# A change to a kernel

A Trainium2 kernel in Tile for eight cores. Each change is traced through the code before it is run; then its result is given, and at the end why.

## The inputs

The reference program's inputs, by name, type and shape, before any split over the cores:

~~~text
x: bfloat16 [2708, 128]
adj: bfloat16 [2708, 2708]
L0_gnn_embed: bfloat16 [128, 128]
L0_gnn_layer: bfloat16 [256, 128]
L0_gnn_embed_bias: bfloat16 [128]
L0_gnn_layer_bias: bfloat16 [128]
L1_gnn_msg_w: bfloat16 [128, 256]
L1_gnn_msg_b: bfloat16 [128]
L1_gnn_upd_w: bfloat16 [128, 256]
L1_gnn_upd_b: bfloat16 [128]
L1_gnn_ln_w: bfloat16 [128]
L1_gnn_ln_b: bfloat16 [128]
L2_gnn_weights: bfloat16 [128, 128]
L3_gnn_W_self: bfloat16 [128, 128]
L3_gnn_W_neigh: bfloat16 [128, 128]
~~~

## The kernel

This version passes the check below. Parts that the changes do not touch are left out, as marked.

~~~python
import concourse.bass as bass
from concourse import mybir
ACT = mybir.ActivationFunctionType
ALU = mybir.AluOpType
BF = mybir.dt.bfloat16
F32 = mybir.dt.float32
U16 = mybir.dt.uint16
I32 = mybir.dt.int32
N = 2708
D = 128
P = 114
T = 3
R = P * T
PAIR = 677
OFF = PAIR - R
DUP = R - OFF
HP = P // 2
HC = HP * T
EPS = 1e-7
MAXT = 1.0 - 1e-6
LN_EPS = 1e-5
GROUPS = [list(range(8))]
ITEMS = 255
LEV = 4
OVA = ITEMS - 2 * P
OVB = ITEMS - P
OV = OVA + OVB
PIECES = ((0, OVA), (OVA, OVA + P), (OVA + P, OV))
SOURCES = ((0, 0, P), (0, P, P), (1, 0, P), (0, 2 * P, OVA), (1, P, P), (1, 2 * P, OVA))
def input_shard_spec():
    rows = ("core_a", "core_b")
    return {"adj": (rows, None), "x": (rows, None)}
def kernel(tc, ins, outs):
    nc = tc.nc
    out = outs[0]
    V, S, G, PE = nc.vector, nc.scalar, nc.gpsimd, nc.tensor
    with tc.sbuf_pool(name="c", bufs=1) as cp, tc.sbuf_pool(name="w", bufs=2) as wp, tc.psum_pool(
        name="tp", bufs=2
    ) as tps, tc.psum_pool(name="mm", bufs=3) as mps, tc.psum_pool(name="ac", bufs=1) as aps, tc.tile_pool(
        name="dr", bufs=1, space=bass.MemoryType.DRAM
    ) as dp:
        def sb(shape, dt, name):
            return cp.tile(shape, dt, name=name)
        def ps(p, *shape):
            tl = mps.tile([D, 512], F32, name="mmps")
            n = 1
            for s in shape:
                n *= s
            v = tl[0:p, 0:n]
            if len(shape) == 2:
                v = v.rearrange("p (a b) -> p a b", a=shape[0])
            elif len(shape) == 3:
                v = v.rearrange("p (a b c) -> p a b c", a=shape[0], b=shape[1])
            return v
        def small(name, w=T):
            return wp.tile([P, w], F32, name=name)
        def tt(o, a, b, op):
            V.tensor_tensor(o, a, b, op=op)
        with tc.manual_schedule(engines={mybir.EngineType.DVE, mybir.EngineType.Activation}):
            pid = nc.sync.partition_id()
            off = nc.sync.snap((pid % 2) * OFF)
            x_bf = sb([P, T, D], BF, "x_bf")
            nc.sync.dma_start(out=x_bf[:], in_=ins["x"][bass.ds(off, R), :].rearrange("(p t) d -> p t d", t=T))
            adjs = sb([P, T, N], BF, "adjs")
            adjv = ins["adj"][bass.ds(off, R), :].rearrange("(p t) j -> p t j", t=T)
            for t in range(T):
                nc.sync.dma_start(out=adjs[:, t, :], in_=adjv[:, t, :])
# ... lines 68 to 70 left out
            b0, b1, updb, lnw, lnb = [vecs[:, i, :] for i in range(5)]
            nc.scalar.dma_start(out=b0, in_=ins["L0_gnn_embed_bias"][:].unsqueeze(0).to_broadcast([D, D]))
            S.preload_act_table_set("natural_log_exp_and_others")
            layer = sb([D, 2, D + 1], BF, "layer")
            nc.sync.dma_start(out=layer[:, :, 0:D], in_=ins["L0_gnn_layer"][:, :].rearrange("(h d) o -> d h o", h=2))
            nc.sync.dma_start(out=b1, in_=ins["L0_gnn_layer_bias"][:].unsqueeze(0).to_broadcast([D, D]))
# ... lines 77 to 84 left out
            w2 = sb([D, D], BF, "w2")
            nc.sync.dma_start(out=w2[:], in_=ins["L2_gnn_weights"][:, :])
            wself = sb([D, D], BF, "wself")
            nc.sync.dma_start(out=wself[:], in_=ins["L3_gnn_W_self"][:, :])
            wngh = sb([D, D], BF, "wngh")
            nc.sync.dma_start(out=wngh[:], in_=ins["L3_gnn_W_neigh"][:, :])
            ident = sb([D, D], BF, "ident")
            G.memset(ident[:], 1.0)
# ... lines 93 to 106 stand in the diff
                while q and us > 0:
# ... lines 108 to 147 stand in the diff
                    V.tensor_scalar(c[:, t, :], src[:, t, :], mv[:, t, 0:1], 0.0, op0=ALU.subtract, op1=ALU.max)
                for t in range(T):
                    V.tensor_scalar(h[:, t, :], c[:, t, :], rstd[:, t : t + 1], None, op0=ALU.mult)
                return h
            def transpose_rows(h, name):
                hT = sb([D, R], BF, name)
                pt = tps.tile([D, 1024], BF, name="tpp")
                for t in range(T):
# ... lines 156 to 230 stand in the diff
                        cc.remote_dma_broadcast_einops(d[:], s, remote_sem=cc.sems[i], repeat="R p f -> S p R f")
# ... lines 232 to 272 stand in the diff
                pt = tps.tile([D, 1024], BF, name="tpp")
                for e in range(na * nt):
                    a, t = a0 + e // nt, t0 + e % nt
                    j0 = PAIR * a + OFF * b
                    PE.transpose(pt[0:P, e * P : (e + 1) * P], adjs[:, it, j0 + t : j0 + R : T], ident[0:P, 0:P])
                o = ajv[:, a0 : a0 + na, b, t0 : t0 + nt, it * P : (it + 1) * P]
                i_ = pt[0:P, 0 : na * nt * P].rearrange("p (a t r) -> p a t r", a=na, t=nt)
                c = 0 if t0 == 0 else 1
                if dve and b == 0:
                    V.tensor_copy(o, i_)
                elif dve:
                    V.tensor_scalar(o, i_, dmask[:, c : c + 1], None, op0=ALU.mult)
                else:
                    S.activation(o, i_, ACT.Copy, scale=dmask[:, c : c + 1] if b else 1.0)
            for it in range(T):
# ... lines 288 to 294 stand in the diff
                S.activation(sjunk[:], h0[:, t, :], ACT.Square, accum_out=ss0[:, t : t + 1])
            junk = sb([D, D], F32, "junk")
            y2 = sb([P, 2], F32, "y2")
            ebf = sb([D, 3], F32, "ebf")
# ... lines 299 to 354 stand in the diff
            hls = sb([P, T, D], F32, "hls")
            S.copy(hls[:], hl)
            for i in range(2):
                V.scalar_tensor_tensor(junk[:], layer[:, i, 0:D], 1.0, b1, op0=ALU.mult, op1=ALU.mult, accum_out=ebf[:, 1 + i : 2 + i])
            V.tensor_copy(layer[:, :, D], ebf[:, 1:3])
            V.scalar_tensor_tensor(junk[0:P], b1[0:P], 1.0, b1[0:P], op0=ALU.mult, op1=ALU.mult, accum_out=y2[:, 1:2])
            hh = small("hh")
            for t in range(T):
                S.activation(sjunk[:], hls[:, t, :], ACT.Square, accum_out=hh[:, t : t + 1])
            xr = sb([P, T, D], F32, "xr")
            S.copy(xr[:], x_bf[:])
# ... lines 366 to 368 left out
            PE.transpose(pt[:, 0:D], msgw[:, 0:D], ident[:])
            PE.transpose(pt[:, D : 2 * D], msgw[:, D : 2 * D], ident[:])
            PE.transpose(pt[:, 2 * D : 3 * D], updw[:, 0:D], ident[:])
            S.copy(wsT[:], pt[:, 0:D].rearrange("k (c f) -> k f c", f=2))
            for g in range(2):
                S.copy(wdT[:, :, g, :], pt[:, D : 2 * D].rearrange("k (c f) -> k f c", f=2))
            u1T = sb([D, D], BF, "u1T")
            S.copy(u1T[:], pt[:, 2 * D : 3 * D])
            u2r = sb([D, 2, 2, 64], BF, "u2r")
            for g in range(2):
                G.tensor_copy(u2r[:, :, g, :], updw[:, D : 2 * D].rearrange("o (c f) -> o f c", f=2))
            pt = tps.tile([D, 1024], BF, name="tpp")
            for f in range(2):
                PE.transpose(pt[:, f * D : (f + 1) * D], u2r[:, f].rearrange("o g c -> o (g c)"), ident[:])
            for g in range(2):
                S.copy(u2D[64 * g : 64 * g + 64, :, g, :], pt[64 * g : 64 * g + 64, 0 : 2 * D].rearrange("k (f o) -> k f o", f=2))
            mb = sb([1, 2, 64], BF, "mb")
            S.copy(mb[:], mrow[:].rearrange("o (c f) -> o f c", f=2))
            updz = sb([1, 3, D], BF, "updz")
            G.memset(updz[:], 0.0)
            S.copy(updz[:, 0, :], updb[0:1, :])
            upd2 = sb([1, 2, D], BF, "upd2")
            for i in range(2):
                S.copy(upd2[:, i, :], updb[0:1, :])
            dat = sb([P, 3, T, 2, 16], BF, "dat")
            hl32 = sb([P, 2, T * 2 * 16], I32, "hl32")
            fl = sb([P, 2, LEV - 1, T], BF, "fl")
            flf = fl[:].rearrange("p h l t -> p (h l t)")
            tot = sb([P, 2, NF], F32, "tot")
            inc = sb([P, 2, NF], F32, "inc")
            pos = sb([P, 2 * NF], F32, "pos")
            pm = sb([P, 2, LEV - 1, T, OV], BF, "pm")
            pmf = pm[:].rearrange("p h l t v -> p (h l t) v")
            psm = sb([P, 2, T, OV], BF, "psm")
            ovd = sb([P, 3, 3, 2, 4], BF, "ovd")
            ptr = sb([P, 3, 2, T, P], BF, "ptr")
            lw = sb([P, NS, 2, 2, 16, 4], BF, "lw")
            wsc = sb([P, NS, 2, 4, 2], BF, "wsc")
# ... lines 407 to 412 stand in the diff
            st = {}
            def src_of(s):
                n = SOURCES[s][2]
                return dat[:, :, s, :, 0:4] if s < T else ovd[0:n, s - T]
            def p_split():
                bflat = best[:].rearrange("p t h k -> p (t h k)")
                bi = bflat.bitcast(I32)
                bu = bflat.bitcast(U16).rearrange("p (n c) -> p n c", c=2)
                V.tensor_copy(dat[:, 2].rearrange("p t h k -> p (t h k)"), bu[:, :, 1].bitcast(BF))
                V.tensor_scalar(hl32[:, 0, :], bi, 0x7C0, None, op0=ALU.bitwise_and)
                V.tensor_scalar(hl32[:, 1, :], bi, 0x3F, None, op0=ALU.bitwise_and)
                for h in range(2):
                    V.tensor_scalar(fl[:, h], dat[:, 2, :, h, 4:16:4].rearrange("p t l -> p l t"), 0.0, None, op0=ALU.is_gt)
                V.tensor_copy(dat[:, 0:2].rearrange("p c t h k -> p (c t h k)"), hl32[:].rearrange("p c n -> p (c n)"))
                cps = ps(P, 2, 2 * NF)
                PE.matmul(cps[:, 1, :], ones[0:P, 0:P], flf)
                PE.matmul(cps[:, 0, :], lstr[:], flf)
# ... lines 430 to 432 left out
            def weights(s):
                g, m0, n = SOURCES[s]
                G.tensor_copy(wsc[0:n, s], src_of(s)[:, 2].unsqueeze(3).to_broadcast([n, 2, 4, 2]))
                nc.sync.dma_start(
                    out=scr[:, g, m0 : m0 + n, :].rearrange("h m e -> m h e"),
                    in_=wsc[0:n, s].rearrange("p h k f -> p h (k f)"),
                )
                if s in (1, 2, 3, 5):
                    lo = 0 if s == 1 else m0
                    lo = P if s == 5 else lo
# ... lines 443 to 465 left out
            def p_ov(i):
                lo, hi = PIECES[i]
# ... lines 468 to 473 left out
            def p_ovd(i):
                lo, hi = PIECES[i]
# ... lines 476 to 486 left out
            def p_idx():
                ipsb = ps(D, 2, 64)
                for g in range(2):
                    mine = [s for s, src in enumerate(SOURCES) if src[0] == g]
                    for h in range(2):
                        for i, s in enumerate(mine):
                            n = SOURCES[s][2]
                            for c in range(2):
                                PE.matmul(
                                    ipsb[64 * g : 64 * g + 64, h, :],
                                    lw[0:n, s, h, c].rearrange("p g k -> p (g k)"),
                                    rst[0:n, s, :],
# ... lines 499 to 504 left out
            fillers.append((1.0, p_split))
            for s in range(T):
                fillers.append((0.27, lambda s=s: p_lw(s)))
            fillers.append((0.8, p_pos))
            for c in range(2 * NF):
                fillers.append((0.17, lambda c=c: p_pm(c)))
            def p_mid():
                for i in range(3):
                    p_ov(i)
                p_psm()
            fillers.append((0.0, p_mid))
            for i in range(3):
                fillers.append((0.36, lambda i=i: (p_ovd(i), p_lw(T + i))))
# ... lines 518 to 529 stand in the diff
                PE.matmul(vx[:, 1, t : t + 1], h0T[:, t * P : (t + 1) * P], layer[:, 0, D : D + 1])
            for t in range(T):
                PE.matmul(vx[:, 2, t : t + 1], vT[:, t * P : (t + 1) * P], layer[:, 1, D : D + 1])
# ... lines 533 to 572 stand in the diff
            dl = [sb([D, HC, 2], BF, f"dl{h}") for h in range(2)]
            for h in range(2):
                dps = ps(D, 2, HC)
                for f in range(2):
                    PE.matmul(dps[:, f, :], wdT[:, f].rearrange("k g c -> k (g c)"), h1v[:, HP * h : HP * (h + 1), :])
                (V.tensor_copy if h == 0 else S.copy)(dl[h][:].rearrange("p n f -> p f n"), dps)
            tab = [sb([D, 8, 2 * HC], BF, f"tab{h}") for h in range(2)]
            gather_rows(tab, [d[:].rearrange("p n f -> p (n f)") for d in dl])
            sita = sb([D, P, 4, 2], BF, "sita")
            sitb = [sb([D, ITEMS - P, 4, 2], BF, f"sitb{h}") for h in range(2)]
            def spread(o, i_, n):
                S.copy(o.rearrange("p m k f -> p m (k f)").rearrange("p m (k f) -> p m k f", f=2), i_.rearrange("p f m -> p m f").unsqueeze(2).to_broadcast([D, n, 4, 2]))
            sps = ps(D, 2, P)
            for f in range(2):
                for g in range(2):
                    o = sps[64 * g : 64 * g + 64, f, :]
                    PE.matmul(o, mb[:, f, :], ones[0:1, 0:P], start=True, stop=False)
                    PE.matmul(o, wsT[:, f, :], h1T[:, 2 * P * g : 2 * P * g + P], start=False, stop=True)
# ... lines 591 to 606 stand in the diff
            hov = ps(D, 2, OV)
            for h in range(2):
                for t in range(T):
                    PE.matmul(hov[:, h, :], h1[:, t, :], psm[:, h, t, :], start=(t == 0), stop=(t == T - 1))
            hovs = sb([D, 2, OV], BF, "hovs")
            V.tensor_copy(hovs[:], hov)
            nb_ = ITEMS - P
            for h in range(2):
                sps = ps(D, 2, nb_)
                for f in range(2):
                    for g in range(2):
                        o = sps[64 * g : 64 * g + 64, f, :]
                        n0_ = P if g == 0 else 0
                        PE.matmul(o, mb[:, f, :], ones[0:1, 0:nb_], start=True, stop=False)
                        if g == 0:
                            PE.matmul(o[:, 0:P], wsT[:, f, :], h1T[:, P : 2 * P], start=False, stop=False)
                        PE.matmul(o[:, n0_:nb_], wsT[:, f, :], hovs[:, h, OVA * g : OVA + OVB * g], start=False, stop=True)
                spread(sitb[h][:], sps, nb_)
            S.preload_act_table_set("gelu_and_others")
            for i, (lo, hi) in enumerate(PIECES):
                pt = tps.tile([D, 1024], BF, name="tpp")
                for n in range(2 * T):
                    PE.transpose(pt[0 : hi - lo, n * P : (n + 1) * P], psm[:, n // T, n % T, lo:hi], ident[0:P, 0:P])
                V.tensor_copy(ptr[0 : hi - lo, i].rearrange("p h t r -> p (h t r)"), pt[0 : hi - lo, 0 : 2 * T * P])
            ovs = sb([P, 3, 2, D], BF, "ovs")
            gts = []
            for h in range(2):
                gt = sb([D, ITEMS, 4, 2], BF, f"gt{h}")
                gts.append(gt)
                G.indirect_copy(
# ... lines 637 to 641 left out
            SUB = ((0, P), (P, ITEMS))
            def g_add(h, c):
                lo, hi = SUB[c]
                V.tensor_tensor(gts[h][:, lo:hi], gts[h][:, lo:hi], sita[:] if c == 0 else sitb[h][:], op=ALU.add)
            def g_gelu(h, c):
                lo, hi = SUB[c]
                S.activation(gts[h][:, lo:hi], gts[h][:, lo:hi], ACT.Gelu)
# ... lines 649 to 662 stand in the diff
                    for t in range(T):
                        PE.matmul(
                            sc1 if t == 1 else new[t],
                            ptr[0 : hi - lo, i, h, t, :],
                            ovs[0 : hi - lo, i, h, :],
# ... lines 668 to 717 stand in the diff
                PE.matmul(y[:, t, :], a2T[:, t * P : (t + 1) * P], w2[:])
            x3 = sb([P, T, D], F32, "x3")
            for t in range(T):
                V.scalar_tensor_tensor(x3[:, t, :], y[:, t, :], 0.0, x2[:, t, :], op0=ALU.max, op1=ALU.add)
            warm(h2, 6)
            h3 = ln_relu(x3, "h3")
            ev3 = [sb([P, 8, D], BF, f"ev3{t}") for t in range(T)]
            gather_rows(ev3, [h3[:, t, :] for t in range(T)])
            h3T = transpose_rows(h3, "h3T")
            hs = ps(P, T, D)
            for t in range(T):
                PE.matmul(hs[:, t, :], h3T[:, t * P : (t + 1) * P], wself[:])
# ... lines 730 to 747 stand in the diff
~~~

## The check

Each version is built for the chip and then run in the instruction-level simulator with its race detector on. The run must end, and the outputs must be finite and agree with the reference within bounds. A version can fail by a data race, a semaphore race, a deadlock, NaN or inf, wrong values, a read of memory that it has not written, or a refusal by the build. The simulator fills memory that was never written with NaN and refuses most reads of bytes that still belong to an earlier tile. Tile gives a tile its slot at its first write; tiles of one tag take their slots in the order in which the code first writes them, while other ready work may be reordered; a deadlock over slots is found when the kernel is built.

## Change 1, to the kernel above

~~~diff
--- before.py
+++ after.py
@@ -93,14 +93,18 @@
             G.affine_select(out=ident[:], in_=ident[:], compare_op=ALU.is_equal, fill=0.0, base=0, pattern=[[-1, D]], channel_multiplier=1)
             epsc = sb([P, 1], F32, "epsc")
             G.memset(epsc[:], LN_EPS)
+            dmask = sb([P, 2], F32, "dmask")
+            G.memset(dmask[:], 1.0)
+            for c, lim in ((0, 3), (1, 2)):
+                G.affine_select(out=dmask[:, c : c + 1], in_=dmask[:, c : c + 1], compare_op=ALU.is_ge, fill=0.0, base=-lim, pattern=[[0, 1]], channel_multiplier=1)
+            kio = sb([P, N], I32, "kio")
+            kiov = kio[:].rearrange("p (a o) -> p a o", a=4)
+            for lo, n, base in ((0, HC, 0), (HC, HC, 0), (R, HC - DUP, HC + DUP), (PAIR - HC, HC, HC)):
+                G.iota(kiov[:, :, lo : lo + n], [[2 * HC, 4], [1, n]], base=base, channel_multiplier=0)
+            key = sb([P, T, N], I32, "key")
+            keyf = key[:].bitcast(F32)
             ones = sb([D, 512], BF, "ones")
             G.memset(ones[:], 1.0)
-            key = sb([P, T, N, 2], U16, "key")
-            keyf = key[:].rearrange("p t j c -> p t (j c)").bitcast(F32)
-            for t in range(T):
-                kv = key[:, t, :, 0].rearrange("p (a o) -> p a o", a=4)
-                for lo, n, base in ((0, HC, 0), (HC, HC, 0), (R, HC - DUP, HC + DUP), (PAIR - HC, HC, HC)):
-                    G.iota(kv[:, :, lo : lo + n], [[2 * HC, 4], [1, n]], base=base, channel_multiplier=0)
             fillers, afillers, dfillers = [], [], []
             def fill(us, q=None):
                 q = fillers if q is None else q
@@ -108,40 +112,47 @@
                     cost, f = q.pop(0)
                     f()
                     us -= cost
-            rsum = sb([P, T], F32, "rsum")
             best = sb([P, T, 2, 16], F32, "best")
             cand = sb([P, T, 2, 8, 8], F32, "cand")
-            def key_copy(t, a):
-                G.tensor_copy(key[:, t, a * PAIR : (a + 1) * PAIR, 1].bitcast(BF), adjs[:, t, a * PAIR : (a + 1) * PAIR])
+            HN = N // 2
+            def make_key(t, b):
+                w = adjs[:, t, b * HN : (b + 1) * HN].bitcast(I32)
+                for par, (sc, op) in enumerate(((16, ALU.logical_shift_left), (-65536, ALU.bitwise_and))):
+                    c = slice(b * HN + par, (b + 1) * HN, 2)
+                    G.scalar_tensor_tensor(key[:, t, c], w, sc, kio[:, c], op0=op, op1=ALU.bitwise_or)
             def seg_max(t, a, q, h, lo, hi):
                 V.max(cand[:, t, h, 2 * a + q, :], keyf[:, t, a * PAIR + lo : a * PAIR + hi])
-            def best_of(t, h):
-                cf = cand[:, t, h].rearrange("p s k -> p (s k)")
-                V.max(best[:, t, h, 0:8], cf)
-                V.match_replace(cf, best[:, t, h, 0:8], cf, 0.0)
-                V.max(best[:, t, h, 8:16], cf)
+            def best_of(t):
+                for h in range(2):
+                    cf = cand[:, t, h].rearrange("p s k -> p (s k)")
+                    V.max(best[:, t, h, 0:8], cf)
+                for h in range(2):
+                    cf = cand[:, t, h].rearrange("p s k -> p (s k)")
+                    V.match_replace(cf, best[:, t, h, 0:8], cf, 0.0)
+                for h in range(2):
+                    cf = cand[:, t, h].rearrange("p s k -> p (s k)")
+                    V.max(best[:, t, h, 8:16], cf)
             for t in range(T):
                 for a in range(4):
-                    key_copy(t, a)
+                    if a % 2 == 0:
+                        make_key(t, a // 2)
                     for seg in ((0, 0, 0, HC), (0, 1, HC, R), (1, 0, R, PAIR - HC), (1, 1, PAIR - HC, PAIR)):
                         fillers.append((0.25, lambda t=t, a=a, seg=seg: seg_max(t, a, *seg)))
-                for h in range(2):
-                    fillers.append((0.4, lambda t=t, h=h: best_of(t, h)))
-            def ln_stats(src):
+                fillers.append((0.8, lambda t=t: best_of(t)))
+            def ln_stats(src, order=range(T)):
                 st = wp.tile([P, T, 6], F32, name="bn_st")
                 mv = wp.tile([P, T, 2], F32, name="bn_mv")
-                for t in range(T):
+                for t in order:
                     V.bn_stats(st[:, t, :], src[:, t, :])
+                for t in order:
                     V.bn_aggr(mv[:, t, :], st[:, t, :])
                 lv = small("ln_lv")
                 S.activation(lv[:], mv[:, :, 1], ACT.Ln, bias=epsc[:])
                 rstd = small("ln_rstd")
                 S.activation(rstd[:], lv[:], ACT.Exp, scale=-0.5)
                 return mv, rstd
-            def ln_relu(src, name, af=0):
+            def ln_relu(src, name):
                 mv, rstd = ln_stats(src)
-                for _ in range(af):
-                    fill(0.1, afillers)
                 c = wp.tile([P, T, D], BF, name="ln_c")
                 h = sb([P, T, D], BF, name)
                 for t in range(T):
@@ -156,75 +167,85 @@
                     PE.transpose(pt[:, t * P : (t + 1) * P], h[:, t, :], ident[0:P, 0:P])
                 V.tensor_copy(hT[:], pt[:, 0:R])
                 return hT
-            def norms(ss, name, inv=True, wait=True):
+            def norm(ss, name):
                 m = small(name + "m")
                 V.tensor_scalar(m[:], ss, EPS * EPS, None, op0=ALU.max)
                 lg_ = small(name + "L")
                 S.activation(lg_[:], m[:], ACT.Ln)
                 n = small(name + "n")
                 S.activation(n[:], lg_[:], ACT.Exp, scale=0.5)
-                rn = None
-                if inv:
-                    rn = small(name + "r")
-                    S.activation(rn[:], lg_[:], ACT.Exp, scale=-0.5)
-                if wait:
-                    fill(0.2)
-                return n, rn
-            def atanh_over(n, rn, name, wait=True):
-                z = small(name + "z")
-                V.tensor_scalar(z[:], n[:], MAXT, None, op0=ALU.min)
-                l1 = small(name + "l1")
-                l2 = small(name + "l2")
-                S.activation(l2[:], z[:], ACT.Ln, bias=1.0, scale=-1.0)
-                S.activation(l1[:], z[:], ACT.Ln, bias=1.0, scale=1.0)
-                fill(0.1, afillers)
-                if wait:
-                    fill(0.2)
+                return n
+            def log_start(ss, name):
+                mp = small(name + "mp")
+                V.tensor_scalar(mp[:], ss, EPS * EPS, MAXT * MAXT, op0=ALU.max, op1=ALU.min)
+                m = small(name + "m")
+                V.tensor_scalar(m[:], ss, EPS * EPS, None, op0=ALU.max)
+                lp, l2, z, lm, l1, rn = [small(name + c) for c in ("lp", "l2", "z", "lm", "l1", "rn")]
+                S.activation(lp[:], mp[:], ACT.Ln)
+                S.activation(l2[:], mp[:], ACT.Ln, bias=1.0, scale=-1.0)
+                S.activation(z[:], lp[:], ACT.Exp, scale=0.5)
+                S.activation(lm[:], m[:], ACT.Ln)
+                S.activation(l1[:], z[:], ACT.Ln, bias=1.0)
+                S.activation(rn[:], lm[:], ACT.Exp, scale=-0.5)
+                return l1, l2, rn
+            def log_end(ls, name):
+                l1, l2, rn = ls
                 d = small(name + "d")
-                tt(d[:], l1[:], l2[:], ALU.subtract)
+                V.scalar_tensor_tensor(d[:], l2[:], -0.5, l1[:], op0=ALU.mult, op1=ALU.add)
                 g = small(name + "g")
-                V.scalar_tensor_tensor(g[:], d[:], 0.5, rn[:], op0=ALU.mult, op1=ALU.mult)
+                tt(g[:], d[:], rn[:], ALU.mult)
                 return g
-            def tanh_over(nu, name):
-                e = small(name + "e")
-                S.activation(e[:], nu[:], ACT.Exp, scale=-2.0)
-                fill(0.1, afillers)
-                fill(0.2)
-                den = small(name + "dd")
-                V.scalar_tensor_tensor(den[:], e[:], 1.0, nu[:], op0=ALU.add, op1=ALU.mult)
-                num = small(name + "nn")
-                V.tensor_scalar(num[:], e[:], -1.0, 1.0, op0=ALU.mult, op1=ALU.add)
-                V.reciprocal(den[:], den[:])
-                r = small(name + "r")
-                tt(r[:], num[:], den[:], ALU.mult)
-                return r
-            def exp_add(gam, pn2, pn, pb, y2, name):
+            def neg_tanh(e, name):
+                d = small(name + "d1")
+                V.tensor_scalar(d[:], e[:], 1.0, None, op0=ALU.add)
+                V.reciprocal(d[:], d[:])
+                th = small(name + "th")
+                V.scalar_tensor_tensor(th[:], e[:], -1.0, d[:], op0=ALU.add, op1=ALU.mult)
+                return th
+            def exp_add(gam, pn2, pn, pb, y2, name, want_norm, af=0.0):
                 nu = small(name + "nu")
                 tt(nu[:], gam[:], pn[:], ALU.mult)
                 V.tensor_scalar(nu[:], nu[:], EPS, None, op0=ALU.max)
-                th = tanh_over(nu, name + "th")
-                a = small(name + "a")
-                tt(a[:], th[:], gam[:], ALU.mult)
-                a2 = small(name + "a2")
-                tt(a2[:], a[:], a[:], ALU.mult)
-                xy2 = small(name + "xy")
-                V.scalar_tensor_tensor(xy2[:], a[:], 2.0, pb, op0=ALU.mult, op1=ALU.mult)
-                x2 = small(name + "x2")
-                tt(x2[:], a2[:], pn2, ALU.mult)
-                den = small(name + "den")
-                V.scalar_tensor_tensor(den[:], x2[:], y2, xy2[:], op0=ALU.mult, op1=ALU.add)
-                na = small(name + "na")
-                V.tensor_scalar(na[:], xy2[:], y2, 1.0, op0=ALU.add, op1=ALU.add)
+                e = small(name + "e")
+                S.activation(e[:], nu[:], ACT.Exp, scale=-2.0)
+                fill(af, afillers)
+                gn, pb2, pnn = small(name + "gn"), small(name + "pb2"), small(name + "pnn")
+                V.reciprocal(nu[:], nu[:])
+                V.scalar_tensor_tensor(gn[:], gam[:], -1.0, nu[:], op0=ALU.mult, op1=ALU.mult)
+                V.scalar_tensor_tensor(pb2[:], pb, 2.0, gn[:], op0=ALU.mult, op1=ALU.mult)
+                tt(pnn[:], gn[:], gn[:], ALU.mult)
+                tt(pnn[:], pnn[:], pn2, ALU.mult)
+                th = neg_tanh(e, name)
+                x2, xy, a, na, nb, den = [small(name + c) for c in ("x2", "xy", "a", "na", "nb", "den")]
+                tt(x2[:], th[:], th[:], ALU.mult)
+                tt(xy[:], th[:], pb2[:], ALU.mult)
+                tt(x2[:], x2[:], pnn[:], ALU.mult)
+                tt(a[:], th[:], gn[:], ALU.mult)
+                V.scalar_tensor_tensor(den[:], x2[:], y2, xy[:], op0=ALU.mult, op1=ALU.add)
+                V.tensor_scalar(na[:], xy[:], y2, 1.0, op0=ALU.add, op1=ALU.add)
                 V.tensor_scalar(den[:], den[:], 1.0, EPS, op0=ALU.add, op1=ALU.max)
-                nb = small(name + "nb")
                 V.tensor_scalar(nb[:], x2[:], -1.0, 1.0, op0=ALU.mult, op1=ALU.add)
                 V.reciprocal(den[:], den[:])
-                tt(na[:], na[:], a[:], ALU.mult)
-                A = small(name + "A")
-                tt(A[:], na[:], den[:], ALU.mult)
-                B = small(name + "B")
-                tt(B[:], nb[:], den[:], ALU.mult)
-                return A, B
+                A, B = small(name + "A"), small(name + "B")
+                q = None
+                if want_norm:
+                    u, w, c, q = [small(name + k) for k in ("qu", "qw", "qc", "q")]
+                    tt(u[:], na[:], x2[:], ALU.mult)
+                    tt(w[:], nb[:], xy[:], ALU.mult)
+                    tt(c[:], nb[:], nb[:], ALU.mult)
+                    tt(u[:], u[:], w[:], ALU.add)
+                    tt(A[:], na[:], a[:], ALU.mult)
+                    tt(u[:], u[:], na[:], ALU.mult)
+                    tt(B[:], nb[:], den[:], ALU.mult)
+                    V.scalar_tensor_tensor(q[:], c[:], y2, u[:], op0=ALU.mult, op1=ALU.add)
+                    tt(A[:], A[:], den[:], ALU.mult)
+                    tt(q[:], q[:], den[:], ALU.mult)
+                    tt(q[:], q[:], den[:], ALU.mult)
+                else:
+                    tt(A[:], na[:], a[:], ALU.mult)
+                    tt(B[:], nb[:], den[:], ALU.mult)
+                    tt(A[:], A[:], den[:], ALU.mult)
+                return A, B, q
             def gather_rows(dst, srcs):
                 with tc.collective(replica_groups=GROUPS, shared_outs=[d[:] for d in dst], sems=len(dst)) as cc:
                     for i, (d, s) in enumerate(zip(dst, srcs)):
@@ -232,41 +253,13 @@
                     for i, d in enumerate(dst):
                         cc.wait_inc(cc.sems[i], 16, acquire=[d[:]])
             def warm(src, n):
-                w = ps(D, 512)
+                w = aps.tile([D, 512], F32, name="acc3")
+                k = src.shape[0]
+                s_ = src[:].rearrange("p t d -> p (t d)") if len(src.shape) == 3 else src[:]
                 for _ in range(n):
-                    PE.matmul(w[:, 0:384], src[:, 0, :], src[:].rearrange("p t d -> p (t d)"))
-            def unit(q, us, f):
-                q.append((us, f))
+                    PE.matmul(w[:, 0:384], s_[:, 0:D], s_[:, 0:384])
             NF = (LEV - 1) * T
-            dmask = sb([P, 2], F32, "dmask")
-            G.memset(dmask[:], 1.0)
-            for c, lim in ((0, 3), (1, 2)):
-                G.affine_select(out=dmask[:, c : c + 1], in_=dmask[:, c : c + 1], compare_op=ALU.is_ge, fill=0.0, base=-lim, pattern=[[0, 1]], channel_multiplier=1)
-            lstr = sb([P, P], BF, "lstr")
-            G.memset(lstr[:], 1.0)
-            G.affine_select(out=lstr[:], in_=lstr[:], compare_op=ALU.is_gt, fill=0.0, base=0, pattern=[[1, P]], channel_multiplier=-1)
-            onf = sb([P, NF], F32, "onf")
-            G.memset(onf[:], 1.0)
-            iov = sb([P, OV], BF, "iov")
-            G.iota(iov[:], [[1, OV]], base=0, channel_multiplier=0, allow_small_or_imprecise_dtypes=True)
             NS = len(SOURCES)
-            hio = sb([P, 4, 4, 4], F32, "hio")
-            G.iota(hio[:].rearrange("p g h k -> p (g h k)"), [[0, 4], [1, 4], [0, 4]], base=0, channel_multiplier=0, allow_small_or_imprecise_dtypes=True)
-            cio = sb([P, 64], F32, "cio")
-            G.iota(cio[:], [[1, 64]], base=0, channel_multiplier=0, allow_small_or_imprecise_dtypes=True)
-            mi = sb([P, 3, NS], I32, "mi")
-            for s, (g, m0, n) in enumerate(SOURCES):
-                G.iota(mi[:, 0, s : s + 1], [[0, 1]], base=m0, channel_multiplier=1)
-            V.tensor_scalar(mi[:, 1, :], mi[:, 0, :], 3, None, op0=ALU.bitwise_and)
-            V.tensor_scalar(mi[:, 2, :], mi[:, 0, :], 2, None, op0=ALU.arith_shift_right)
-            mf = sb([P, 2, NS], F32, "mf")
-            V.tensor_copy(mf[:], mi[:, 1:3, :])
-            msk = sb([P, NS, 64], BF, "msk")
-            rst = sb([P, NS, 64], BF, "rst")
-            u2D = sb([D, 2, 2, D], BF, "u2D")
-            G.memset(u2D[:], 0.0)
-            zrow = sb([1, 512], BF, "zrow")
-            G.memset(zrow[:], 0.0)
             adjT = sb([P, 24, R], BF, "adjT")
             ajv = adjT[:].rearrange("p (a b t) r -> p a b t r", a=4, b=2)
             def adj_block(it, a0, na, b, t0, nt, dve):
@@ -288,7 +281,7 @@
                 for i, blk in enumerate(((0, 2, 0, 0, 3), (2, 2, 0, 0, 3), (0, 4, 1, 1, 2), (0, 4, 1, 0, 1))):
                     dve = i < 1
                     (dfillers if dve else afillers).append((0.5, lambda it=it, blk=blk, dve=dve: adj_block(it, *blk, dve)))
-            h0 = ln_relu(x_bf, "h0", af=1)
+            h0 = ln_relu(x_bf, "h0")
             ss0 = sb([P, T], F32, "ss0")
             sjunk = sb([P, D], F32, "sjunk")
             for t in range(T):
@@ -299,56 +292,71 @@
             V.scalar_tensor_tensor(junk[:], embed[:, 0:D], 1.0, b0, op0=ALU.mult, op1=ALU.mult, accum_out=ebf[:, 0:1])
             V.tensor_copy(embed[:, D : D + 1], ebf[:, 0:1])
             h0T = transpose_rows(h0, "h0T")
-            fill(0.1, afillers)
-            pp = ps(P, T, D)
-            ppb = ps(P, T)
+            ppx = mps.tile([D, 512], F32, name="mmps")
+            pp = ppx[0:P, 0 : T * D].rearrange("p (t d) -> p t d", t=T)
+            ppb = ppx[0:P, T * D : T * D + T]
             for t in range(T):
                 PE.matmul(pp[:, t, :], h0T[:, t * P : (t + 1) * P], embed[:, 0:D])
             for t in range(T):
                 PE.matmul(ppb[:, t : t + 1], h0T[:, t * P : (t + 1) * P], embed[:, D : D + 1])
-            n0, rn0 = norms(ss0[:], "n0")
+            l_n0 = log_start(ss0[:], "n0")
             V.scalar_tensor_tensor(junk[0:P], b0[0:P], 1.0, b0[0:P], op0=ALU.mult, op1=ALU.mult, accum_out=y2[:, 0:1])
             pn2 = small("pn2")
             for t in range(T):
                 S.activation(sjunk[:], pp[:, t, :], ACT.Square, accum_out=pn2[:, t : t + 1])
-            gam = atanh_over(n0, rn0, "n0")
             pb = small("pb")
             V.tensor_copy(pb[:], ppb)
-            pn, _ = norms(pn2[:], "pn", inv=False)
-            A, B = exp_add(gam, pn2[:], pn, pb[:], y2[:, 0:1], "ea")
-            A2 = small("A2")
-            tt(A2[:], A[:], pn2[:], ALU.mult)
-            AB = small("AB")
-            tt(AB[:], B[:], pb[:], ALU.mult)
-            B2 = small("B2")
-            tt(B2[:], B[:], B[:], ALU.mult)
-            V.scalar_tensor_tensor(A2[:], AB[:], 2.0, A2[:], op0=ALU.mult, op1=ALU.add)
-            tt(A2[:], A2[:], A[:], ALU.mult)
-            V.scalar_tensor_tensor(B2[:], B2[:], y2[:, 0:1], A2[:], op0=ALU.mult, op1=ALU.add)
-            nq, rnq = norms(B2[:], "nq")
-            zeta = atanh_over(nq, rnq, "nq")
-            zA = small("zA")
-            tt(zA[:], zeta[:], A[:], ALU.mult)
-            zB = small("zB")
-            tt(zB[:], zeta[:], B[:], ALU.mult)
+            fill(0.4)
+            gam = log_end(l_n0, "n0")
+            pn = norm(pn2[:], "pn")
+            fill(0.2)
+            A, B, q_ = exp_add(gam, pn2[:], pn, pb[:], y2[:, 0:1], "ea", True, af=1.2)
+            l_q = log_start(q_[:], "nq")
+            hb = sb([P, T, D], F32, "hb")
+            lt = sb([P, T, D], F32, "lt")
+            for t in range(T):
+                V.tensor_scalar(lt[:, t, :], b0[0:P], B[:, t : t + 1], None, op0=ALU.mult)
+                V.scalar_tensor_tensor(hb[:, t, :], pp[:, t, :], A[:, t : t + 1], lt[:, t, :], op0=ALU.mult, op1=ALU.add)
+            zeta = log_end(l_q, "nq")
             lg = sb([P, T, D], BF, "lg")
-            lt = sb([P, T, D], F32, "lt")
-            for t in range(T):
-                S.mul(lt[:, t, :], b0[0:P], zB[:, t : t + 1])
-            for t in range(T):
-                V.scalar_tensor_tensor(lg[:, t, :], pp[:, t, :], zA[:, t : t + 1], lt[:, t, :], op0=ALU.mult, op1=ALU.add)
+            for t in range(T):
+                V.tensor_scalar(lg[:, t, :], hb[:, t, :], zeta[:, t : t + 1], None, op0=ALU.mult)
             ev0 = [sb([P, 8, D], BF, f"ev0{t}") for t in range(T)]
             gather_rows(ev0, [lg[:, t, :] for t in range(T)])
+            fill(99, afillers)
             fill(99, dfillers)
-            fill(99, afillers)
-            def spmm_T(ev, name):
+            def spmm_T(ev, name, scale=None):
                 acc = ps(D, R)
                 for n in range(24):
                     t, q = divmod(n, 8)
                     PE.matmul(acc, ev[t][:, q, :], adjT[:, 3 * q + t, :], start=(n == 0), stop=(n == 23))
                 aT = sb([D, R], BF, name)
-                V.tensor_copy(aT[:], acc)
+                if scale is None:
+                    V.tensor_copy(aT[:], acc)
+                else:
+                    tt(aT[:], acc, scale, ALU.mult)
                 return aT, acc
+            lstr = sb([P, P], BF, "lstr")
+            G.memset(lstr[:], 1.0)
+            G.affine_select(out=lstr[:], in_=lstr[:], compare_op=ALU.is_gt, fill=0.0, base=0, pattern=[[1, P]], channel_multiplier=-1)
+            onf = sb([P, NF], F32, "onf")
+            G.memset(onf[:], 1.0)
+            iov = sb([P, OV], BF, "iov")
+            G.iota(iov[:], [[1, OV]], base=0, channel_multiplier=0, allow_small_or_imprecise_dtypes=True)
+            hio = sb([P, 4, 4, 4], F32, "hio")
+            G.iota(hio[:].rearrange("p g h k -> p (g h k)"), [[0, 4], [1, 4], [0, 4]], base=0, channel_multiplier=0, allow_small_or_imprecise_dtypes=True)
+            cio = sb([P, 64], F32, "cio")
+            G.iota(cio[:], [[1, 64]], base=0, channel_multiplier=0, allow_small_or_imprecise_dtypes=True)
+            mi = sb([P, 3, NS], I32, "mi")
+            for s, (g, m0, n) in enumerate(SOURCES):
+                G.iota(mi[:, 0, s : s + 1], [[0, 1]], base=m0, channel_multiplier=1)
+            mf = sb([P, 2, NS], F32, "mf")
+            msk = sb([P, NS, 64], BF, "msk")
+            rst = sb([P, NS, 64], BF, "rst")
+            u2D = sb([D, 2, 2, D], BF, "u2D")
+            G.memset(u2D[:], 0.0)
+            zrow = sb([1, 512], BF, "zrow")
+            G.memset(zrow[:], 0.0)
             hl = ps(P, T, D)
             for t in range(T):
                 PE.matmul(hl[:, t, :], h0T[:, t * P : (t + 1) * P], layer[:, 0, 0:D])
@@ -407,6 +415,9 @@
             scr = dp.tile([2, 2, ITEMS, 8], BF, name="scr")
             wb = sb([D, 2, ITEMS, 4, 2], BF, "wb")
             idx = sb([D, 2, 64], U16, "idx")
+            V.tensor_scalar(mi[:, 1, :], mi[:, 0, :], 3, None, op0=ALU.bitwise_and)
+            V.tensor_scalar(mi[:, 2, :], mi[:, 0, :], 2, None, op0=ALU.arith_shift_right)
+            V.tensor_copy(mf[:], mi[:, 1:3, :])
             for s, (g, m0, n) in enumerate(SOURCES):
                 G.tensor_scalar(msk[0:n, s, :], hio[0:n].rearrange("p g h k -> p (g h k)"), mf[0:n, 0, s : s + 1], None, op0=ALU.is_equal)
                 G.tensor_scalar(rst[0:n, s, :], cio[0:n], mf[0:n, 1, s : s + 1], None, op0=ALU.is_equal)
@@ -518,12 +529,20 @@
             fillers.append((0.0, p_idx))
             fillers.append((0.2, p_idx2))
             warm(lg, 12)
-            fill(6.0)
+            fill(5.0)
             vT, vacc = spmm_T(ev0, "vT")
+            deg_ = aps.tile([D, 512], F32, name="acc2")
+            for J in range(24):
+                PE.matmul(deg_[:, 0:R], ones[0:P, 0:D], adjT[:, J, :], start=(J == 0), stop=(J == 23))
+            rdeg = sb([D, R], F32, "rdeg")
+            def p_deg():
+                V.tensor_scalar(rdeg[:], deg_[:, 0:R], 1.0, None, op0=ALU.max)
+                V.reciprocal(rdeg[:], rdeg[:])
             vsq = sb([D, R], BF, "vsq")
             S.activation(vsq[:], vacc, ACT.Square)
-            vl = ps(P, T, D)
-            vx = ps(P, 3, T)
+            vlx = mps.tile([D, 512], F32, name="mmps")
+            vl = vlx[0:P, 0 : T * D].rearrange("p (t d) -> p t d", t=T)
+            vx = vlx[0:P, T * D : T * D + 3 * T].rearrange("p (i t) -> p i t", i=3)
             for t in range(T):
                 PE.matmul(vx[:, 0, t : t + 1], vsq[:, t * P : (t + 1) * P], ones[:, 0:1])
             for t in range(T):
@@ -533,40 +552,49 @@
             for t in range(T):
                 PE.matmul(vl[:, t, :], vT[:, t * P : (t + 1) * P], layer[:, 1, 0:D])
             vxs = sb([P, 3, T], F32, "vxs")
-            nv, _ = norms(vx[:, 0, :], "nv", inv=False)
+            nv = norm(vx[:, 0, :], "nv")
+            e_v = small("e_v")
+            S.activation(e_v[:], nv[:], ACT.Exp, scale=-2.0)
             V.tensor_copy(vxs[:], vx)
-            beta = tanh_over(nv, "bt")
             vv = small("vv")
             hv = small("hv")
             for t in range(T):
                 S.activation(sjunk[:], vl[:, t, :], ACT.Square, accum_out=vv[:, t : t + 1])
-            nb2 = small("nb2")
-            tt(nb2[:], beta[:], beta[:], ALU.mult)
-            tt(nb2[:], nb2[:], vxs[:, 0, :], ALU.mult)
+            rnv, qv = small("rnv"), small("qv")
+            V.reciprocal(rnv[:], nv[:])
+            tt(qv[:], rnv[:], rnv[:], ALU.mult)
+            tt(qv[:], qv[:], vxs[:, 0, :], ALU.mult)
+            thv = neg_tanh(e_v, "bt")
+            nb2, beta = small("nb2"), small("beta")
+            tt(nb2[:], thv[:], thv[:], ALU.mult)
+            V.scalar_tensor_tensor(beta[:], thv[:], -1.0, rnv[:], op0=ALU.mult, op1=ALU.mult)
+            tt(nb2[:], nb2[:], qv[:], ALU.mult)
             tt(nb2[:], nb2[:], ss0[:], ALU.add)
-            rb = small("rb")
-            ncn, rnc = norms(nb2[:], "nc", wait=False)
+            l_c = log_start(nb2[:], "nc")
             for t in range(T):
                 V.scalar_tensor_tensor(junk[0:P], vl[:, t, :], 1.0, hls[:, t, :], op0=ALU.mult, op1=ALU.mult, accum_out=hv[:, t : t + 1])
-            rn2 = small("rn2")
+            rn2, rb = small("rn2"), small("rb")
             tt(rn2[:], beta[:], vv[:], ALU.mult)
+            tt(rb[:], beta[:], vxs[:, 2, :], ALU.mult)
             V.scalar_tensor_tensor(rn2[:], hv[:], 2.0, rn2[:], op0=ALU.mult, op1=ALU.add)
+            tt(rb[:], rb[:], vxs[:, 1, :], ALU.add)
             tt(rn2[:], rn2[:], beta[:], ALU.mult)
             tt(rn2[:], rn2[:], hh[:], ALU.add)
-            tt(rb[:], beta[:], vxs[:, 2, :], ALU.mult)
-            tt(rb[:], rb[:], vxs[:, 1, :], ALU.add)
             rr = sb([P, T, D], F32, "rr")
-            rn, _ = norms(rn2[:], "rn", inv=False, wait=False)
+            rn = norm(rn2[:], "rn")
             for t in range(T):
                 V.scalar_tensor_tensor(rr[:, t, :], vl[:, t, :], beta[:, t : t + 1], hls[:, t, :], op0=ALU.mult, op1=ALU.add)
-            alc = atanh_over(ncn, rnc, "nc", wait=False)
-            A1, B1 = exp_add(alc, rn2[:], rn, rb[:], y2[:, 1:2], "eb")
+            alc = log_end(l_c, "nc")
+            fill(0.2)
+            A1, B1, _ = exp_add(alc, rn2[:], rn, rb[:], y2[:, 1:2], "eb", False)
             x1 = sb([P, T, D], F32, "x1")
-            st1 = wp.tile([P, T, 6], F32, name="bn_st")
-            for t in range(T):
-                V.scalar_tensor_tensor(lt[:, t, :], b1[0:P], B1[:, t : t + 1], xr[:, t, :], op0=ALU.mult, op1=ALU.add)
-            for t in range(T):
-                V.scalar_tensor_tensor(x1[:, t, :], rr[:, t, :], A1[:, t : t + 1], lt[:, t, :], op0=ALU.mult, op1=ALU.add)
+            for t in range(1, T):
+                S.mul(lt[:, t, :], b1[0:P], B1[:, t : t + 1])
+            V.scalar_tensor_tensor(lt[:, 0, :], b1[0:P], B1[:, 0:1], xr[:, 0, :], op0=ALU.mult, op1=ALU.add)
+            V.scalar_tensor_tensor(x1[:, 0, :], rr[:, 0, :], A1[:, 0:1], lt[:, 0, :], op0=ALU.mult, op1=ALU.add)
+            for t in range(1, T):
+                V.scalar_tensor_tensor(rr[:, t, :], rr[:, t, :], A1[:, t : t + 1], xr[:, t, :], op0=ALU.mult, op1=ALU.add)
+                tt(x1[:, t, :], rr[:, t, :], lt[:, t, :], ALU.add)
             h1 = ln_relu(x1, "h1")
             h1T = transpose_rows(h1, "h1T")
             h1v = h1T[:].rearrange("k (t p) -> k p t", t=T)
@@ -591,16 +619,15 @@
             spread(sita[:], sps, P)
             b1_ = aps.tile([D, 512], F32, name="acc1")
             b2_ = aps.tile([D, 512], F32, name="acc2")
-            b3_ = aps.tile([D, 512], F32, name="acc3")
             bank1 = b1_[0:P, 0 : 2 * D].rearrange("p (b d) -> p b d", b=2)
             bank2 = b2_[0:P, 0 : 3 * D].rearrange("p (b d) -> p b d", b=3)
-            bank3 = b3_[0:OVA, :].rearrange("p (h b d) -> p h b d", h=2, b=2)
             new = [bank1[:, 0, :], bank2[:, 0, :], bank1[:, 1, :]]
             sc1 = b2_[0:P, 3 * D : 4 * D]
             PE.matmul(b1_[0:P, 0 : 2 * D], ones[0:1, 0:P], upd2[:].rearrange("p b d -> p (b d)"), start=True, stop=False)
             PE.matmul(b2_[0:P, 0 : 3 * D], ones[0:1, 0:P], updz[:].rearrange("p b d -> p (b d)"), start=True, stop=False)
             for t in range(T):
                 PE.matmul(new[t], h1T[:, t * P : (t + 1) * P], u1T[:], start=False, stop=False)
+            fillers.append((0.9, p_deg))
             x1b = sb([P, T, D], F32, "x1b")
             tt(x1b[:], x1[:], lnb[0:P].unsqueeze(1).to_broadcast([P, T, D]), ALU.add)
             fill(99)
@@ -649,14 +676,21 @@
             def g_mul(h, c):
                 lo, hi = SUB[c]
                 V.tensor_tensor(gts[h][:, lo:hi], gts[h][:, lo:hi], wb[:, h, lo:hi], op=ALU.mult)
+                V.tensor_tensor(gts[h][:, lo:hi, 0:2], gts[h][:, lo:hi, 0:2], gts[h][:, lo:hi, 2:4], op=ALU.add)
             def g_sum(h, c):
                 for m0, n in ((0, P),) if c == 0 else ((2 * P, OVA), (P, P)):
                     dst = bank1 if m0 == 0 else bank2[:, 0 : 2 + h : 1 + h, :] if m0 == P else bank3[:, h]
-                    for k in range(4):
+                    for k in range(2):
                         for f in range(2):
-                            PE.matmul(dst, gts[h][:, m0 : m0 + n, k, f], u2D[:, f], start=(m0 > P and k == 0 and f == 0), stop=((m0 > P or (m0 == P and h == 1)) and k == 3 and f == 1))
+                            PE.matmul(
+                                dst,
+                                gts[h][:, m0 : m0 + n, k, f],
+                                u2D[:, f],
+                                start=(m0 > P and k == 0 and f == 0),
+                                stop=((m0 > P or (m0 == P and h == 1)) and k == 1 and f == 1),
+                            )
             def g_ov(h):
-                V.tensor_copy(ovs[0:OVA, 0:3:2, h, :], bank3[:, h])
+                S.copy(ovs[0:OVA, 0:3:2, h, :], bank3[:, h])
                 V.tensor_copy(ovs[:, 1, h, :], bank2[:, 1 + h, :])
             def g_scatter(h):
                 for i, (lo, hi) in enumerate(PIECES):
@@ -668,50 +702,49 @@
                             start=(t == 1 and h == 0 and i == 0),
                             stop=(t == 1 and h == 1 and i == 2),
                         )
-            warm(h1, 20)
+            warm(u2D[:].rearrange("k f b o -> k (f b o)"), 10)
+            b3_ = aps.tile([D, 512], F32, name="acc3")
+            bank3 = b3_[0:OVA, :].rearrange("p (h b d) -> p h b d", h=2, b=2)
+            g_add(0, 1)
+            g_gelu(0, 1)
             g_add(0, 0)
             g_gelu(0, 0)
-            g_add(0, 1)
-            g_gelu(0, 1)
+            g_mul(0, 1)
+            g_sum(0, 1)
+            g_add(1, 1)
+            g_gelu(1, 1)
             g_mul(0, 0)
             g_sum(0, 0)
-            g_add(1, 1)
-            g_gelu(1, 1)
-            g_mul(0, 1)
-            g_sum(0, 1)
             g_add(1, 0)
             g_gelu(1, 0)
             g_mul(1, 1)
             g_sum(1, 1)
             g_ov(0)
+            g_scatter(0)
+            g_mul(1, 0)
             g_ov(1)
-            g_mul(1, 0)
-            g_scatter(0)
             g_scatter(1)
             g_sum(1, 0)
             PE.matmul(b1_[0:P, 0 : 2 * D], zrow[:, 0:P], zrow[:, 0 : 2 * D], start=False, stop=True)
             gl = sb([P, T, D], F32, "gl")
-            S.copy(gl[:, 1, :], sc1)
+            V.tensor_copy(gl[:, 1, :], sc1)
             tt(gl[:, 1, :], gl[:, 1, :], new[1], ALU.add)
             S.activation(gl[:, 1, :], gl[:, 1, :], ACT.Gelu)
             S.activation(gl[:, 0:3:2, :], bank1, ACT.Gelu)
             S.preload_act_table_set("natural_log_exp_and_others")
             tt(gl[:, 1, :], gl[:, 1, :], h1[:, 1, :], ALU.add)
             tt(gl[:, 0:3:2, :], gl[:, 0:3:2, :], h1[:, 0:3:2, :], ALU.add)
-            mv, rstd = ln_stats(gl)
+            mv, rstd = ln_stats(gl, (1, 0, 2))
             x2 = sb([P, T, D], F32, "x2")
             for t in range(T):
                 V.scalar_tensor_tensor(gl[:, t, :], gl[:, t, :], mv[:, t, 0:1], lnw[0:P], op0=ALU.subtract, op1=ALU.mult)
             for t in range(T):
                 V.scalar_tensor_tensor(x2[:, t, :], gl[:, t, :], rstd[:, t : t + 1], x1b[:, t, :], op0=ALU.mult, op1=ALU.add)
-            warm(h1, 12)
+            warm(h1, 10)
             h2 = ln_relu(x2, "h2")
             ev2 = [sb([P, 8, D], BF, f"ev2{t}") for t in range(T)]
             gather_rows(ev2, [h2[:, t, :] for t in range(T)])
-            warm(h2, 8)
-            ajunk = sb([P, N], BF, "ajunk")
-            for t in range(T):
-                S.activation(ajunk[:], adjs[:, t, :], ACT.Copy, accum_out=rsum[:, t : t + 1])
+            warm(h2, 6)
             a2T, _ = spmm_T(ev2, "a2T")
             y = ps(P, T, D)
             for t in range(T):
@@ -730,18 +763,19 @@
             warm(h3, 8)
             base = sb([P, T, D], F32, "base")
             tt(base[:], hs, x3[:], ALU.add)
-            rdeg = sb([P, T], F32, "rdeg")
-            V.tensor_scalar(rdeg[:], rsum[:], 1.0, None, op0=ALU.max)
-            V.reciprocal(rdeg[:], rdeg[:])
-            a3T, _ = spmm_T(ev3, "a3T")
+            a3T, _ = spmm_T(ev3, "a3T", rdeg[:])
             yn = ps(P, T, D)
             ob = sb([P, T, D], BF, "ob")
             for t in range(T):
                 PE.matmul(yn[:, t, :], a3T[:, t * P : (t + 1) * P], wngh[:])
-                V.scalar_tensor_tensor(ob[:, t, :], yn[:, t, :], rdeg[:, t : t + 1], base[:, t, :], op0=ALU.mult, op1=ALU.add)
+            tt(ob[:], yn, base[:], ALU.add)
             ev4 = sb([P, 8, T * D], BF, "ev4")
             gather_rows([ev4], [ob[:].rearrange("p t d -> p (t d)")])
             ev4v = ev4[:].rearrange("p (a b) e -> p a b e", b=2)
-            for b in range(2):
-                o = bass.AP(tensor=out[:, :].tensor, offset=out[OFF * b : OFF * b + 1, :].offset, ap=[[T * D, P], [PAIR * D, 4], [1, T * D]])
-                (nc.sync if b else nc.scalar).dma_start(out=o, in_=ev4v[:, :, b, :])
+            o0 = out[:, :].offset
+            def rows(r0, n):
+                return bass.AP(tensor=out[:, :].tensor, offset=o0 + r0 * D, ap=[[T * D, n], [PAIR * D, 4], [1, T * D]])
+            nc.sync.dma_start(out=rows(0, P), in_=ev4v[:, :, 0, :])
+            nc.scalar.dma_start(out=rows(OFF + 9, P - 3), in_=ev4v[3:P, :, 1, :])
+            o = bass.AP(tensor=out[:, :].tensor, offset=o0 + R * D, ap=[[T * D, 1], [PAIR * D, 4], [1, 2 * D]])
+            nc.scalar.dma_start(out=o, in_=ev4v[2:3, :, 1, D:])
~~~

### Trace

1. Hunks in order.
   - Constants: `dmask` moves up; new `kio` [P, N] I32; `key` becomes [P, T, N] I32.
   - Keys: `make_key` on GpSimd replaces `key_copy`; `best_of(t)` covers both h.
   - Math: `norm`, `log_start`, `log_end`, `neg_tanh` and a new `exp_add` replace the old helpers.
   - `warm` uses tag acc3 instead of mmps; setup memsets and iotas move later.
   - `ppx` and `vlx` each join two PSUM tiles into one bank; `hb` is new.
   - `deg_` in acc2 and `rdeg` [D, R] replace `rsum` and `ajunk`; `p_deg` becomes a filler.
   - x1 is split over two engines; `g_mul` folds four k into two; `g_ov` is partly on ScalarE; the gelu order changes.
   - The stores of `out` become three DMAs.

2. Keys. Does `kio` cover every column? HC=171, R=342, DUP=7: the pieces are 0..170, 171..341, 342..505 and 506..676, which is 677 per a and 2708 in all. The largest value is 342*3+170=1196, within the 0x7C0|0x3F that `p_split` separates. In `make_key`, HN=1354, so `w` has 677 words, starting at byte 0 or 2708 of a row of 5416, all multiples of 4. The slice `slice(b * HN + par, (b + 1) * HN, 2)` has 677 entries for par 0 and par 1. The even element is the low half, shifted left by 16; the odd one is masked with 0xFFFF0000; the OR adds the index. This gives the same word as the old U16 pair. Columns 0..1353 are made at a=0, before `seg_max` of a=0 and 1; a=2 makes the rest.

3. Is the operand legal? Input, `kio` and output are all I32 and in SBUF, and both ops are bit ops. For the Vector engine the Trainium skill says an immediate in raw-bit mode is a raw pattern; for this form on GpSimd the Trainium skill does not say. No printed line contradicts it, but some risk stays.

4. `exp_add`. With th=-tanh(nu) and gn=-gam/nu, a=th*gn is tanh(nu)*gam/nu, as before. xy=th*2*pb*gn=2*a*pb, and x2=th²*gn²*pn2=a²*pn2. q=(na²x2+na*nb*xy+nb²y2)/den², which is A²pn2+2AB*pb+B²y2, the old `B2`. `nu` is overwritten by its reciprocal after ScalarE reads it; Tile tracks that.

5. `log_end`: l1-0.5*ln(1-z²) is ln(1+z)-0.5*(ln(1+z)+ln(1-z)), the old 0.5*(l1-l2). Can ln meet 0? mp is at most MAXT², about 1-2e-6, so 1-mp is positive in fp32. `beta` is -thv*rnv=tanh(nv)/nv. lg=(pp*A+b0*B)*zeta matches zA and zB. x1 for t of 1 and 2 is rr*A1+xr plus b1*B1, the same sum.

6. Joined banks. `ppx` uses 384+3=387 columns and `vlx` 384+9=393, within 512. Each matmul there is a single one, so a later start clears bits but not finished data. ScalarE reads `pp` and VectorE reads `ppb` from one bank: does that collide? Both belong to one tile, and Tile serializes two engines on one bank within a tensor. That closes it. The pools still ask for 2+3+3=8 banks.

7. acc2 slot. `deg_` is written by 24 matmuls after `fill(99, afillers)` and `fill(99, dfillers)` have finished `adjT`. `b2_` is first written before `fillers.append((0.9, p_deg))` in the text, yet needs the slot that `p_deg` frees. Is that a cycle? `p_deg` runs at `fill(99)`, on DVE, in manual order. What precedes it there is `x1b` and the remaining fillers; the printed ones use mmps tiles, `best`, `dat` and `psm`, none of them bank1 or bank2. PE is not in the manual set, so filler matmuls can go ahead of the waiting `b2_` matmul. No edge leads from `b2_` back to `p_deg`. `hov` and `ovs` come later. No printed cycle.

8. Does `p_deg` run? The filler costs sum to roughly 25, under 99, so yes, before `spmm_T(ev3, "a3T", rdeg[:])`. `deg_` sums `adjT` over its partitions and 24 blocks. The duplicates are masked, so each output column holds the row sum, in the same t*P+p order as `acc`. Scaling columns before `wngh` equals scaling output rows after it.

9. acc3. The warm on `lg`, the warm on `u2D`, then `b3_`, then the warm on `h1` follow in code order; `b3_` is read last by `g_ov(1)`, before the next warm's text. No reader of a tile comes after the next one's first write. `u2D` is fully set by `G.memset` and the copies before its warm, and its view is 512 wide, enough for 0:384.

10. `g_mul` and `g_sum`. After the product, k 0 and 1 take in k 2 and 3; `g_sum` then runs k of 0, 1 with stop at k==1. The sums are the same up to bf16 rounding. The block (0,1) writes bank2 blocks 0 and 1, and (1,1) blocks 0 and 2; bank3 gets h=0 then h=1, each with its own start, the first finished before the second.

11. `g_scatter(0)` now stands before `g_ov(1)`. Its `sc1` matmul has start set, in bank2, and its stop only comes with h==1, i==2. So `g_ov(1)` reads bank2 block 2 while the `sc1` group is open. Does that lose data? The Trainium skill on PSUM says a start clears bits over the bank, not data, and that hardware allows a synchronised read during a group. Blocks 0, 1 and 2 get no further matmul after `g_sum(1, 1)`, so cleared bits do no harm there. No start falls between `g_scatter(0)` and `g_scatter(1)` in bank2, so `sc1` accumulates. PE writes and the DVE read share a tile, so they are serialized. What stays open is whether the simulator objects to an open group in the bank; finished columns are read, and nothing printed says it does.

12. `g_ov` on ScalarE copies [27, 2, D] from PSUM to `ovs`; shapes match and the engine may read PSUM. `bank3` is defined before its first call.

13. Moved setup. `lstr`, `onf`, `iov`, `mi`, `msk`, `rst` and `zrow` are used only by code traced later; `p_split` is appended later too, so the early fills of `fillers` pop only `seg_max`. `mf` is written just before the `msk` loop reads it. `dmask` precedes `adj_block`.

14. Output. `rows(0, P)` writes rows 0..341 of each pair. `rows(OFF + 9, P - 3)` starts at 344 and covers 333 rows, to 676. The last DMA writes 342 and 343 from partition 2, t of 1 and 2: 335+6+1=342. All 677 rows are covered once.

15. SBUF grows by `kio` 10832, `hb` 1536 and `rdeg` about 1356, less `ajunk` 5416, so near 8 KiB plus small tiles. The named large tiles sum to roughly 150 to 165 KiB; with the small tiles added the total is still under 208, though not by much.

16. Forecast: no certain fault. The riskiest new access is the bank2 read in `g_ov(1)` inside the open `sc1` group, closed by the rule that start clears bits only and by `g_sum(1, 1)` having finished block 2. Next come the GpSimd bit operation and the acc2 reuse. The version is expected to pass.

Verdict before the run: it passes the check (chance of passing: 69 in 100).

### Result

The version was refused by the build.

~~~text
ValueError: I-163: Engine Pool is invalid for TensorScalarPtr instruction. Must be DVE. A scalar_tensor_tensor runs only on the Vector engine (DVE), and the compiler refuses the program. Use nc.vector.scalar_tensor_tensor
~~~

## Trying a fix

The message says that a scalar_tensor_tensor, built as TensorScalarPtr, was given to the Pool engine and may run only on DVE. The one printed line that does this is `G.scalar_tensor_tensor(key[:, t, c], w, sc, kio[:, c], op0=op, op1=ALU.bitwise_or)` in `make_key`; every other printed scalar_tensor_tensor is issued from `V`. The change set it off by replacing `G.tensor_copy` in `key_copy`. Step 3 weighed the immediate and the dtypes, not whether Pool has the form. A repair that stays on GpSimd must put the bf16 bits above an index of at most 1196 in each word with operations that Pool has. Moving the line to `V` would also answer the message, but puts key making into the manual DVE order. Two half-word `G.tensor_copy` calls keep it on GpSimd, with `kio` still shared.

~~~diff
--- before.py
+++ after.py
@@ -98,5 +98,5 @@
             for c, lim in ((0, 3), (1, 2)):
                 G.affine_select(out=dmask[:, c : c + 1], in_=dmask[:, c : c + 1], compare_op=ALU.is_ge, fill=0.0, base=-lim, pattern=[[0, 1]], channel_multiplier=1)
-            kio = sb([P, N], I32, "kio")
+            kio = sb([P, N], U16, "kio")
             kiov = kio[:].rearrange("p (a o) -> p a o", a=4)
             for lo, n, base in ((0, HC, 0), (HC, HC, 0), (R, HC - DUP, HC + DUP), (PAIR - HC, HC, HC)):
@@ -117,8 +117,8 @@
             HN = N // 2
             def make_key(t, b):
-                w = adjs[:, t, b * HN : (b + 1) * HN].bitcast(I32)
-                for par, (sc, op) in enumerate(((16, ALU.logical_shift_left), (-65536, ALU.bitwise_and))):
-                    c = slice(b * HN + par, (b + 1) * HN, 2)
-                    G.scalar_tensor_tensor(key[:, t, c], w, sc, kio[:, c], op0=op, op1=ALU.bitwise_or)
+                c = slice(b * HN, (b + 1) * HN)
+                halves = key[:, t, c].bitcast(U16).rearrange("p (j c) -> p j c", c=2)
+                G.tensor_copy(halves[:, :, 0], kio[:, c])
+                G.tensor_copy(halves[:, :, 1].bitcast(BF), adjs[:, t, c])
             def seg_max(t, a, q, h, lo, hi):
                 V.max(cand[:, t, h, 2 * a + q, :], keyf[:, t, a * PAIR + lo : a * PAIR + hi])
~~~

Pool now gets only copies: U16 indices into the low halves and bf16 data into the high halves, so all 1354 words of each half row are written before their `seg_max`. The kernel before the change already used such U16 iotas and bf16 views. `kio` shrinks to 5416 bytes per partition. The view on the sliced `key` is new. The larger risk is a fault the refusal hid, chiefly the acc2 reuse, where `p_deg` is traced after the first write of `b2_`. Chance of passing: 66 in 100.

The patched version passed the check.

The run confirms that the patched version builds and passes; it was not run on a chip. The cause's "an index of at most 1196" is false: the last piece ends at 171+170=341, so the largest index is 3*342+341=1367, which U16 holds. The patch cures the fault and gives up only the fused shift-or-mask and OR on whole words; `kio` and GpSimd key making stay.

## Why change 1 failed

The deciding rule comes from the message: this instruction belongs to the Vector engine alone, so the dtype, the immediates and the shapes do not enter. The call is reached while the kernel is traced, for each `t` in `range(T)` where `a % 2 == 0`, so no order of the work avoids it. Before the change `key_copy` used `G.tensor_copy`, which Pool accepts, and that protected these lines.

On a chip. The build refuses this version, so no program exists and nothing reaches a chip.

The trace in hindsight. Step 3 went wrong. It quoted no line, asked whether the operand was legal, and settled for "Input, `kio` and output are all I32 and in SBUF, and both ops are bit ops", leaving some risk open. Whether the engine takes the instruction was never asked by itself, and step 16 ranked the GpSimd operation below the bank2 read. The printed code gave a strong hint in its contrast between `V` and `G`, though the rule itself is only in the message.

Step 2's largest value is wrong, and the first cause took it over: 1196 uses 170 as the last offset, but the third and fourth pieces have bases 178 and 171 and both end at 341. The true 1367 is still within 0x7FF, so the separation in `p_split` holds. The rest of step 2's arithmetic and its bit layout hold, but describe an instruction that cannot be built. Step 15 gives `rdeg` about 1356 bytes; its 342 fp32 values take 1368, which leaves the total near 8 KiB.

Step 11's open-group read in `g_ov(1)` and step 7's acc2 reuse are untouched by the repair and stand in the patched version, which passed, so neither is a fault for this check.

To carry over. When a change moves a call to another engine or introduces one there, check that the engine accepts that very instruction before checking dtypes and layout; a `scalar_tensor_tensor` on GpSimd is refused.
